# A change to a kernel

A Trainium2 kernel in raw Bass. Each change is traced through the code before it is run; then its result is given, and at the end why.

## The inputs

The reference program's inputs, by name, type and shape:

~~~text
x: float32 [1250, 1024]
src: int32 [20000]
dst: int32 [20000]
L0_gnn_W: float32 [1024, 1024]
L0_gnn_b: float32 [1024]
L0_mix_Wq: float32 [1024, 1024]
L0_mix_bq: float32 [1024]
L0_mix_Wk: float32 [1024, 1024]
L0_mix_bk: float32 [1024]
L0_mix_Wv: float32 [1024, 1024]
L0_mix_bv: float32 [1024]
L0_mix_Wo: float32 [1024, 1024]
L0_mix_bo: float32 [1024]
L0_mix_P: float32 [16, 64, 64]
L0_ffn_Wg: float32 [8, 1024, 128]
L0_ffn_Wu: float32 [8, 1024, 128]
L0_ffn_Wd: float32 [8, 128, 1024]
L0_ffn_Wr: float32 [1024, 8]
L0_ffn_temperature: float32 [1]
~~~

## The kernel

This version passes the check below. Parts that the changes do not touch are left out, as marked.

~~~python
from contextlib import ExitStack
import concourse.bass as bass
import numpy as np
from concourse import mybir
F32 = mybir.dt.float32
F32R = mybir.dt.float32r
F16 = mybir.dt.float16
I32 = mybir.dt.int32
ALU = mybir.AluOpType
ACT = mybir.ActivationFunctionType
AX_X = mybir.AxisListType.X
RMAX = bass.bass_isa.ReduceOp.max
P = 128
N = 1250
D = 1024
NT = (N + P - 1) // P
NP = NT * P
KC = D // P
W = D // 2
BANK = 512
HD = 64
E_EDGES = 20000
NCH = (E_EDGES + 4 * P - 1) // (4 * P) * 4
NEXP = 8
# ... lines 25 to 31 left out
NWIN = NP // WIN
# ... lines 33 to 39 left out
HALF = NT // 2
# ... lines 41 to 60 left out
    for hf in range(2):
# ... lines 62 to 72 left out
    for hf in range(2):
# ... lines 74 to 84 left out
OS = OH + 40960
# ... lines 86 to 89 left out
def gps_layer(nc, x, src, dst, wk_nat, wq_nat, pbd, bk_col, bq_col, wv_pan, bv, wh_pan, bh, wo_t, bo,
              wgu_pan, wd_pan, wr_t, temp, out):
    ctx = ExitStack()
    with ctx:
        def at(name, shape, dt, off):
            return nc.alloc_sbuf_tensor_at(name, shape, dt, offset=off)
        def sem(name):
            return ctx.enter_context(nc.semaphore(name))
# ... lines 98 to 109 left out
        mr_d = dram("mr_d", [2, P, KC, W])
        mt_d = dram("mt_d", [4, 2, P, 4, W])
        c_d = dram("c_d", [NT, P, NP])
# ... lines 113 to 117 left out
        (ident, wr, wrs, zlog, wexp, dis, vscale, tmp_t, flag, degi, lnw, stats0, bqf) = lay_out((
            ("ident", [P, P], F32), ("wr", [P, KC * NEXP], F32), ("wrs", [P, KC, 2 * NEXP], F32R),
            ("zlog", [P, NT * NEXP], F32), ("wexp", [P, NT * NEXP], F32), ("dis", [P, NT], F32),
            ("vscale", [P, NT], F32), ("tmp_t", [P, 2], F32), ("flag", [P, 1], I32), ("degi", [P, 2], F32),
            ("lnw", [P, 2, 20], F32), ("stats0", [P, NT, 12], F32), ("bqf", [P, KC], F32)), OC, TOP)
# ... lines 123 to 164 left out
        mixR = [at(f"mix{k}R", [P, W], F32, OS + 8192 + 2048 * k) for k in range(4)]
        mixL = [at(f"mix{k}L", [P, W], F32R, OS + 8192 + 2048 * k) for k in range(4)]
        mixH = at("mixH", [P, W], F32R, OS)
        own = at("own", [P, 4, P], F32, OS + 2048)
# ... lines 169 to 175 left out
        cR = [at(f"cR{k}", [P, NT, P], F32, off) for k, off in enumerate(coff)]
        cL = [at(f"cL{k}", [P, NT, P], F32R, off) for k, off in enumerate(coff)]
        cH = [at(f"cH{k}", [P, NT, P], F32R, off + 5120) for k, off in enumerate(coff)]
        xz = [[at(f"xz{h}{k}", [P, W], F32, OS + 8192 * h + 2048 * k) for k in range(2)] for h in range(2)]
# ... lines 180 to 186 left out
        guR = at("guR", [P, 2, 2, KC, P], F32, OW1)
        guL = at("guL", [P, 2, 2, KC, P], F32R, OW1)
        guH = at("guH", [P, 2, 2, KC, P], F32R, OW1 + 16384)
# ... lines 190 to 194 left out
        wdH = [at(f"wd{q}H", [P, 4, W], F32R, off) for q, off in enumerate(
            (OW0, OW0 + 16384, OH, OH + 16384, OX + 20480, OW1, OW1 + 16384))]
        wdL = [at(f"wd{q}L", [P, 4, W], F32R, off) for q, off in enumerate(
            (OW0 + 8192, OW0 + 24576, OH + 8192, OH + 24576, OX + 28672, OW1 + 8192, OW1 + 24576))]
        hx_off = ((OS, OS + 8192, OS + 4096), (OS + 2048, OS + 6144, OX + 36864))
        hxH = [[at(f"hx{s}{k}H", [P, 4, P], F32R, off) for k, off in enumerate(hx_off[s])] for s in range(2)]
        hxL = [[at(f"hx{s}{k}L", [P, 4, P], F32R, off + 2048) for k, off in enumerate(hx_off[s])] for s in range(2)]
# ... lines 202 to 212 left out
        def by4(rows):
            return rows.rearrange("q (k n) -> q k n", k=4)
# ... lines 215 to 230 left out
        def ob(d):
            first, last, room = next(load for load in O_LOADS if load[0] <= d < load[1])
            room += d - first
            return ob_few[:, room, :] if room < 4 else ob_many[:, room - 4, :] if room < 12 else ob_fifth[:]
        def ob_in(d):
            n = next(n for n, load in enumerate(O_LOADS) if load[0] <= d < load[1])
            return in_o[O_LANDING[n]], 16 * O_LANDING[:n + 1].count(O_LANDING[n]) + (16, 16, 16, 16, 112, 96)[O_LANDING[n]]
        def x1_rows(hf, t):
            if hf == 0 and t < HALF:
                return by4(rows4[:, t, :] if t < 4 else row5[:])
            return tokens(0, hf, t)
        def room(s, d):
            if s:
                return by4(ob(d))
            return x1_rows(*down_out(d))
        def room_in(s, d):
            if s:
                return ob_in(d)
# ... lines 249 to 255 stand in the diff
        def bank(b, n=BANK):
            return ps[:, b * BANK:b * BANK + n]
        def job_bank(name):
            return bank(2 + JOB[name] % 3)
        def t1_bank(t, h):
            return bank(6 + h if t == 1 else h)
        PAIR = ((0, 1), (5, 6), (2, 3), (4, 7))
        D_BANK = (0, 1, 5, 6, 2, 3, 4, 7)
        def down_bank(group, r):
            return bank(D_BANK[(group * HALF + r) % 8])
# ... lines 266 to 277 left out
        m_st = [sem(f"m_st{k}") for k in range(2)]
        in_bh = sem("in_bh")
        deg_way = sem("deg_way")
# ... lines 281 to 287 stand in the diff
        in_wb = [sem(f"in_wb{k}") for k in range(2)]
        in_gu = [[sem(f"in_gu{k}_{g}") for g in range(2)] for k in range(2)]
        in_d = [sem(f"in_d{k}") for k in range(2)]
        wd_st = [sem(f"wd_st_{part}") for part in ("hi", "lo")]
# ... lines 292 to 334 left out
        c_own = sem("c_own")
# ... lines 336 to 342 left out
        t2_done = sem("t2_done")
        x2h = sem("x2h")
        x2l = sem("x2l")
# ... lines 346 to 352 left out
        gu_hi = sem("gu_hi")
        gu_lo = sem("gu_lo")
# ... lines 355 to 358 left out
        wd_mix = sem("wd_mix")
        wd_hi = sem("wd_hi")
        wd_lo = sem("wd_lo")
# ... lines 362 to 393 left out
        def _(sp):
# ... lines 395 to 448 left out
            for t in range(NT):
                for w in WINDOWS.get(NT + t, ()):
# ... lines 451 to 473 left out
            def store_m(g, h):
# ... lines 475 to 479 left out
                sp.dma_start(mr_d[h, :, g, :], mR[:, k % 2, :]).then_inc(m_st[k % 2], 16)
# ... lines 481 to 513 left out
            sp.wait_ge(*made(("q", 23)))
            load_panel(1, wh_pan[1])
            for p in range(2):
# ... lines 517 to 533 stand in the diff
                    source = mt_d[q - 2, part] if 2 <= q < 6 else m_d[q // 6, part, :, blocks, :]
                    sp.dma_start((mwH, mwL)[part][q % 2][:].bitcast(F32), source).then_inc(in_w[0][2 * (q % 2) + part], 16)
            def load_q(t):
                sp.wait_ge(*made(("h", 1, t)))
                cols = slice(t * P, (t + 1) * P)
# ... lines 539 to 571 stand in the diff
                sp.dma_start(room(0, d), by4(source)).then_inc(room_in(0, d)[0], 16)
            def load_c(i):
                t, before = i % NT, C_BEFORE[i]
# ... lines 575 to 577 left out
                sp.dma_start(cR[C_ROOM[i]][:], c_d[:, :, t * P:(t + 1) * P].rearrange("c q r -> q c r"))\
# ... lines 579 to 581 left out
            sp.wait_ge(wd_st[0], 256)
            sp.wait_ge(wd_st[1], 256)
            sp.dma_start(rows4[:], x[0:4, :, 0:W].rearrange("t q n -> q t n")).then_inc(in_o[4], 16)
            load_row(4)
            for q in range(2, 7):
                sp.wait_ge(d_mm, HALF * (q - 1))
                load_mix_panel(q)
# ... lines 589 to 592 left out
            sp.wait_ge(own_st, 160)
# ... lines 594 to 603 left out
            def store_sums(i):
                hf, t = i // NT, i % NT
                sp.wait_ge(a_dr, i + 1)
                sp.dma_start(by4(x1_d[t][:, hf * W:(hf + 1) * W]), x1_rows(hf, t)).then_inc(x1_st[t % 4], 16)
            def load_gu(e):
# ... lines 609 to 611 left out
                for g in range(2):
                    source = wgu_pan[e // 4, g].rearrange("q (k n) -> q k n", n=W)[:, :, e % 4 * P:(e % 4 + 1) * P]
                    sp.dma_start(guR[:, p, g], source).then_inc(in_gu[p][g], 16)
# ... lines 615 to 639 left out
            def load_down(k, rows_half, cols_half, landing):
                source = wd_pan[cols_half].rearrange("q (k n) -> q k n", n=W)[:, 4 * rows_half:4 * rows_half + 4, :]
                sp.dma_start(wdq[k][:], source).then_inc(in_d[landing // 5], 16)
            def store_down(k, part):
                sp.wait_ge((wd_hi, wd_lo)[part], 16 + k + 1)
                sp.dma_start(wd_d[MADE[k] - 2, part], (wdH, wdL)[part][1][:].bitcast(F32)).then_inc(wd_st[part], 16)
# ... lines 646 to 648 left out
            def make_panels(n):
# ... lines 650 to 657 left out
                if n == 8:
                    store_down(1, 1)
                    sp.wait_ge(wd_st[0], 256 + 32)
# ... lines 661 to 669 left out
                if n == 14:
# ... lines 671 to 673 left out
                    sp.wait_ge(wd_st[1], 256 + 80)
# ... lines 675 to 692 left out
            sp.wait_ge(wd_st[0], 256 + 80)
# ... lines 694 to 719 left out
        def _(pool):
            pool.memset(ident[:], 0.0).then_inc(ident_ok, 1)
            pool.wait_ge(ident_ok, 1)
            pool.affine_select(out=ident[:], in_=ident[:], compare_op=ALU.not_equal, fill=1.0, base=0,
# ... lines 724 to 758 left out
            for w in range(NWIN):
# ... lines 760 to 762 left out
                pool.tensor_tensor(acc[:], acc[:], cw[:, w % 3, :], ALU.add).then_inc(acc_step, 1)
# ... lines 764 to 774 left out
            for j in range(24):
# ... lines 776 to 780 left out
                    pool.wait_ge(dg_max, 1)
                    pool.partition_all_reduce(degi[:, 1:2], degi[:, 0:1], P, RMAX).then_inc(dg_max, 1)
                if j in (15, 17, 19, 21):
# ... lines 784 to 796 stand in the diff
                for n in range(4 * k, 4 * k + 4):
                    room_of = MIX_MADE[n % 4][0]
                    pool.wait_ge(wd_mix, 4 * k + 4)
# ... lines 800 to 805 stand in the diff
                pool.wait_ge(u_ok, 2 * HALF * s + (0, HALF, 0)[g] + r + 1)
                earlier = u3(s, r) if g == 1 else u2[s][:, r]
                pool.tensor_tensor(room(s, d), room(s, d), earlier, ALU.add).then_inc(o_sum, 1)
            for d in range(HALF, 2 * NT):
                add_earlier(0, d)
            def add_bias(d):
                pool.wait_ge(d_dr, d + 1)
                pool.tensor_tensor(room(0, d), room(0, d), by4(bob[:, W:D]), ALU.add).then_inc(x_in[1], 1)
# ... lines 814 to 825 left out
            def gu_low(e):
                p = e % 2
                for g in range(2):
                    pool.wait_ge(gu_hi, 2 * e + g + 1)
                    pool.tensor_tensor(guL[:, p, g], guR[:, p, g], guH[:, p, g].bitcast(F32), ALU.subtract)\
                        .then_inc(gu_lo, 1)
            def mixed_panel(k):
# ... lines 833 to 839 stand in the diff
                pool.wait_ge(wd_hi, 16 + k + 1)
                if 1 <= k < 5:
                    pool.wait_ge(wd_st[1], 256 + 16 * k)
                if k:
                    pool.wait_ge(wd_mix, 16 + (0, 1, 2, 3, 4, 4, 4)[k])
                pool.tensor_tensor(wdL[low][:], wdq[source][:], wdH[high][:].bitcast(F32), ALU.subtract).then_inc(wd_lo, 1)
# ... lines 846 to 870 left out
        def _(act):
# ... lines 872 to 885 left out
            def x_hi(t, h):
                act.wait_ge(t1_done, 2 * t + h + 1)
                act.activation(xnH[:, 4 * h:4 * h + 4, t * P:(t + 1) * P],
                               t1_bank(t, h).rearrange("q (k n) -> q k n", k=4), ACT.Copy).then_inc(xh_done, 1)
            def panel_hi(k, piece, use):
                kcs = slice(2 * piece, 2 * piece + 2)
                act.wait_ge(in_w[k][piece], 16 * use)
                act.activation(wH[k][:, kcs, :], wR[k][:, kcs, :], ACT.Copy).then_inc(pan_hi, 1)
            def fold_high(f, kc):
                name = ("fold", f, kc)
                act.wait_ge(*made(name))
                act.activation(wH[(1, 1, 0, 1)[f]][:, kc, :], job_bank(name), ACT.Copy).then_inc(fold_hi, 1)
# ... lines 898 to 912 left out
            for t in range(NT):
# ... lines 914 to 920 left out
                if t == 1:
                    act.wait_ge(bias_mm, 1)
                    folded = bank(5, 2 * KC).rearrange("q (c k) -> q k c", k=2)
                    act.activation(bkf[:], folded[:, 0, :], ACT.Copy).then_inc(bias_ev, 1)
                    act.activation(bqf[:], folded[:, 1, :], ACT.Copy, scale=1.0 / HD ** 0.5).then_inc(bias_ev, 1)
                if t == 2:
                    act.wait_ge(bias_mm, 2)
                    act.activation(fbr[:], bank(5)[0:KC, P:2 * P], ACT.Copy).then_inc(bias_ev, 1)
                if 1 <= t <= KC:
                    fold_high(0, t - 1)
            def window_out(w):
# ... lines 932 to 935 left out
                act.activation(cw[:, w % 3, :], bank(6 + w % 2, SRCG), ACT.Copy).then_inc(win_out, 1)
# ... lines 937 to 940 left out
            for s in range(NT, 4 * NT):
# ... lines 942 to 946 left out
                for w in WINDOWS.get(s, ()):
# ... lines 948 to 962 left out
            def wo_high(g):
# ... lines 964 to 966 left out
                act.activation(woH[g % 2][:], woR[g % 2][:], ACT.Copy).then_inc(wo_hi, 1)
            def m_high(g, h):
# ... lines 969 to 972 left out
                act.activation(mH[:, k % 2, :], job_bank(name), ACT.Copy).then_inc(m_hi, 1)
            for j in range(24):
                if j == 0:
# ... lines 976 to 980 left out
                    act.activation(kvH[:, 0:4, :], kvF0[:], ACT.Copy).then_inc(kv_hi, 1)
                    act.wait_ge(kvf, 4)
                    act.activation(kvH[:, 4:8, :], kvF1[:], ACT.Copy).then_inc(kv_hi, 1)
# ... lines 984 to 998 left out
            def h_high(hf, t):
# ... lines 1000 to 1002 left out
                act.activation(target, source, ACT.Copy, scale=dis[:, t:t + 1]).then_inc(h_hi, 1)
            for c in range(3):
                act.wait_ge(q_st[c], 16 * KC)
# ... lines 1006 to 1012 stand in the diff
                act.activation(mixH[:], mixR[MIX_MADE[n % 4][0]][:], ACT.Copy).then_inc(wd_hi, 1)
            def token_high(s, i):
                q, r = divmod(i, HALF)
                if q in (0, 1, 4) and s == 0:
                    act.wait_ge(in_q[q // 4], 32 * HALF)
# ... lines 1018 to 1024 left out
                if s == 0 and i == 0:
                    act.wait_ge(own_st, 160)
                    act.wait_ge(wd_st[0], 256)
                    act.wait_ge(wd_lo, 16)
                if s == 0 and i == 1:
                    act.wait_ge(wd_st[1], 256)
# ... lines 1031 to 1034 left out
                if i >= 3:
                    act.wait_ge(d_mm, 7 * HALF * s + i - 2)
                act.activation(hxH[s][i % 3][:], hx_source(s, i), ACT.Copy).then_inc(hx_hi, 1)
# ... lines 1038 to 1053 stand in the diff
                    first_product_out(0, i - 3)
            def count_high(i):
                k = C_ROOM[i]
                act.wait_ge(in_c[i % 4], 16 * (i // 4 + 1))
                act.activation(cH[k][:], cR[k][:], ACT.Copy).then_inc(c_hi, 1)
            def x2_hi(t, h):
                act.wait_ge(t2_done, 2 * t + h + 1)
# ... lines 1061 to 1067 stand in the diff
            def ln2_out(t):
                act.wait_ge(x1s, NT + X2_STEPS * (t + 1))
                if t >= 2:
                    act.wait_ge(t2_done, 2 * (t - 1))
# ... lines 1072 to 1099 stand in the diff
                if k == 0:
                    act.wait_ge(c_lo, 2 * NT)
                act.wait_ge(a_done, 2 * NT)
                act.activation(zTs[:, first * P:last * P], bank((4, 7, 4)[k])[0:2 * NEXP, 0:(last - first) * P],
                               ACT.Copy).then_inc(z_out, 1)
            z_evac(0)
            z_evac(1)
# ... lines 1107 to 1113 stand in the diff
                act.wait_ge(gate_mm, n + 1)
                if n >= 2:
                    act.wait_ge(prod_step, 2 * (n - 2) + 2)
                act.activation(sil[:, n % 2, 0:cols], bank(PAIR[n % 4][0], cols), ACT.Silu).then_inc(silu_done, 1)
# ... lines 1118 to 1126 stand in the diff
                    act.wait_ge(wd_mix, 16 + k)
                if k in (1, 3, 4):
                    act.wait_ge(wd_st[0], 256 + 16 * k)
                if k == 6:
                    act.wait_ge(wd_st[0], 256 + 80)
                if k:
                    act.wait_ge(wd_lo, 16 + (k if k < 6 else 5))
                act.activation(wdH[target][:], wdq[source][:], ACT.Copy).then_inc(wd_hi, 1)
# ... lines 1135 to 1140 left out
            act.activation(wT[:], bank(4)[0:NT * NEXP, 0:P], ACT.Copy).then_inc(wT_out, 1)
            gate(0)
            for n in range(24):
                e, c = n // 3, n % 3
# ... lines 1145 to 1151 stand in the diff
                    token_high(1, n - 20)
            for i in range(2, 7 * HALF):
                token_high(1, i)
# ... lines 1155 to 1157 left out
        def _(dve):
# ... lines 1159 to 1163 left out
            def refine(value, y, t, out_y, step, s):
# ... lines 1165 to 1168 left out
                dve.tensor_scalar(t, t, -0.5, 1.5, ALU.mult, ALU.add).then_inc(step, 1)
# ... lines 1170 to 1172 left out
            def refine_row(value, y, t, out_y, step, s):
                dve.tensor_scalar(t, y, y, value, ALU.mult, ALU.mult).then_inc(step, 1)
                dve.wait_ge(step, s + 1)
                dve.tensor_scalar(t, t, -0.5, 1.5, ALU.mult, ALU.add).then_inc(step, 1)
# ... lines 1177 to 1179 left out
            def ln1_stats(t):
# ... lines 1181 to 1187 left out
                dve.tensor_scalar(st[:, 14:15], st[:, 13:14], EPS, None, ALU.add).then_inc(ln_step, 1)
# ... lines 1189 to 1204 left out
            def v_out(hf, t):
# ... lines 1206 to 1211 left out
                dve.tensor_tensor(vst[:, t, :], job_bank(name), bvb[:], ALU.add).then_inc(ev, 1)
            def k_out(hf, t):
# ... lines 1214 to 1219 left out
                dve.tensor_tensor(ktmp[:, t % 2, :], job_bank(name), kbb[:], ALU.add).then_inc(ev, 1)
# ... lines 1221 to 1330 left out
            def kv_out(hf):
# ... lines 1332 to 1335 left out
                for k in range(2):
                    own = slice(k * HD, (k + 1) * HD)
                    dve.tensor_copy(target[own, :, own], bank(5, 4 * HD).rearrange("q (g m) -> q g m", g=4)[own, :, :])\
                       .then_inc(kvf, 1)
            for s in range(NT, 4 * NT):
# ... lines 1341 to 1344 left out
                for portion in PORTIONS.get(s, ()):
# ... lines 1346 to 1368 left out
            for j in range(24):
# ... lines 1370 to 1373 left out
                if j == 0:
                    for hf in range(2):
                        own = slice(4 * hf, 4 * hf + 4)
                        dve.wait_ge(kv_hi, hf + 1)
                        dve.tensor_tensor(kvL[:, own, :], (kvF0, kvF1)[hf][:], kvH[:, own, :].bitcast(F32), ALU.subtract)\
                           .then_inc(kv_lo, 1)
                if j == 1:
                    dve.wait_ge(deg_mm, 1)
                    dve.tensor_scalar(drow[:], bank(6)[0:4, 0:SRCG], 1.0, None, ALU.add).then_inc(dg, 1)
# ... lines 1383 to 1392 left out
            def h_out(hf, t):
# ... lines 1394 to 1397 left out
                dve.tensor_tensor(htmp[:, t % 2, :], job_bank(name), bhb[:, hf * W:(hf + 1) * W], ALU.add)\
                   .then_inc(ev, 1)
            def h_low(hf, t):
                dve.wait_ge(h_hi, hf * NT + t + 1)
                if hf == 0:
                    low, high, source = hL0[:, t, :], hH0[:, t, :], htmp[:, t % 2, :]
                else:
                    cols = slice(t * P, (t + 1) * P)
                    low, high = xnL[:, 0:4, cols], xnH[:, 0:4, cols]
                    source = htmp[:, t % 2, :].rearrange("q (k n) -> q k n", k=4)
                dve.scalar_tensor_tensor(out=low, in0=source, scalar=dis[:, t:t + 1], in1=high.bitcast(F32),
                                         op0=ALU.mult, op1=ALU.subtract).then_inc(h_lo, 1)
            def token_low(s, i):
                dve.wait_ge(hx_hi, 7 * HALF * s + i + 1)
# ... lines 1412 to 1417 stand in the diff
            def third_sum(s, r):
                dve.tensor_tensor(tokens(s, 0, r + HALF), tokens(s, 0, r), tokens(s, 0, r + HALF), ALU.subtract).then_inc(hs, 1)
            def fourth_sum(s, r):
                dve.tensor_tensor(tokens(s, 1, r), tokens(s, 1, r), hs2[s][:, r], ALU.subtract).then_inc(hs, 1)
            def result(s, d, group):
# ... lines 1423 to 1426 left out
                dve.tensor_tensor(room(s, d), by4(down_bank(group, d % HALF)), room(s, d), ALU.add).then_inc(d_dr, 1)
            def product_out(s, j):
# ... lines 1429 to 1434 left out
                elif q == 2:
                    dve.wait_ge(p1_out, HALF * s + r + 1)
                    dve.tensor_tensor(u2[s][:, r], by4(down_bank(1, r)), u2[s][:, r], ALU.add).then_inc(u_ok, 1)
                elif q == 3:
                    dve.wait_ge(u_ok, 2 * HALF * s + r + 1)
                    dve.tensor_tensor(u3(s, r), by4(down_bank(2, r)), u2[s][:, r], ALU.add).then_inc(u_ok, 1)
# ... lines 1441 to 1459 left out
            for hf in range(2):
                for t in range(NT):
                    if hf and t == NT - 1:
                        token_low(0, 0)
# ... lines 1464 to 1470 stand in the diff
                dve.wait_ge(d_dr, t + 1)
                dve.tensor_tensor(x1_rows(0, t), x1_rows(0, t), by4(bob[:, 0:W]), ALU.add).then_inc(x_in[0], 1)
            def add_sums(i):
# ... lines 1474 to 1476 left out
                dve.scalar_tensor_tensor(out=x1_rows(hf, t), in0=by4(bank(5 + i % 2)), scalar=dis[:, t:t + 1],
                                         in1=x1_rows(hf, t), op0=ALU.mult, op1=ALU.add).then_inc(a_dr, 1)
# ... lines 1479 to 1482 left out
            def ln2(t):
# ... lines 1484 to 1487 left out
                dve.tensor_scalar(st[:, 14:15], st[:, 13:14], EPS, None, ALU.add).then_inc(x1s, 1)
# ... lines 1489 to 1495 left out
            def x2_low(t):
                for h in range(2):
                    dve.wait_ge(x2h, 2 * t + h + 1)
                    if h:
                        dve.wait_ge(x1_st[t % 4], 16 * (X1_HALVES[t % 4] + t // 4 + 1))
# ... lines 1501 to 1520 stand in the diff
                rs[0] += 1
                dve.wait_ge(rt, rs[0])
# ... lines 1523 to 1529 left out
            sums = bank(7, 2 * NT * NEXP).rearrange("q (t k e) -> q t k e", t=NT, k=2)
            route(dve.tensor_copy(by_tile(zlog[:]), sums[:, :, 0, :]))
            route(dve.tensor_tensor(by_tile(zlog[:]), by_tile(zlog[:]), sums[:, :, 1, :], ALU.add))
# ... lines 1533 to 1535 left out
            route(dve.tensor_scalar(r_inh, r_inh, 1.0, None, ALU.add))
            route(dve.reciprocal(r_inh, r_inh))
            route(dve.tensor_scalar(r_dist, r_inh, CENTER, None, ALU.subtract))
            route(dve.tensor_scalar(r_c, r_inh, -1.0, CENTER, ALU.mult, ALU.add))
# ... lines 1540 to 1545 left out
            route(dve.tensor_reduce(r_s, by_tile(r_w), AX_X, ALU.add))
# ... lines 1547 to 1551 left out
            for k in range(2):
# ... lines 1553 to 1557 left out
                if k == 0:
                    route(dve.tensor_copy(r_mask, r_eq))
                    route(dve.scalar_tensor_tensor(out=r_c, in0=r_eq, scalar=-2.0, in1=r_c, op0=ALU.mult,
                                                   op1=ALU.add))
            route(dve.tensor_tensor(r_mask, r_mask, r_eq, ALU.add))
            route(dve.tensor_tensor(r_fb, r_fb, r_mask, ALU.mult))
            def normalise(m):
                route(dve.tensor_reduce(r_s, by_tile(m), AX_X, ALU.add))
# ... lines 1566 to 1570 left out
            route(dve.tensor_scalar(r_none, r_none, -1.0, 1.0, ALU.mult, ALU.add))
            route(dve.tensor_tensor(by_tile(r_w), by_tile(r_w), spread(r_none), ALU.mult))
            route(dve.tensor_tensor(r_w, r_w, r_fb, ALU.add))
# ... lines 1574 to 1576 left out
            def product(n):
# ... lines 1578 to 1583 left out
                dve.tensor_tensor(prd[:, n % 2, 0:cols], bank(PAIR[n % 4][1], cols), wB[n % 2][:, 0:cols], ALU.mult)\
# ... lines 1585 to 1598 left out
        def _(pe):
# ... lines 1600 to 1602 left out
            def transposes(t):
                pe.wait_ge(xn_done, t + 1)
                for h in range(2):
# ... lines 1606 to 1609 left out
                    for k in range(4):
                        kc = 4 * h + k
                        mm = pe.transpose(t1_bank(t, h)[:, k * P:(k + 1) * P], xn[:, t % 2, kc * P:(kc + 1) * P], ident[:])
                    mm.then_inc(t1_done, 1)
# ... lines 1614 to 1616 left out
            def rows(name, t, w, ready=None):
                free_bank(name)
                target, cols = job_bank(name), slice(t * P, (t + 1) * P)
                for kc in range(KC):
# ... lines 1621 to 1626 left out
                    mm = pe.matmul(target, xnL[:, kc, cols], wH[w][:, kc, :], start=False, stop=(kc == KC - 1))
                mm.then_inc(mm_done, 1)
            def fold(f, kc):
# ... lines 1630 to 1632 left out
                for g in range(4):
                    mm = pe.matmul(job_bank(name)[:, g * P:(g + 1) * P], foldin[:, n % 2, g, :],
                                   pbd_s[:, f % 2 * 4 + g, :], start=True, stop=True)
                mm.then_inc(mm_done, 1)
            def folded_biases():
                pe.wait_ge(in_const, 48)
                for c in range(KC):
                    mm = pe.matmul(bank(5)[:, 2 * c:2 * c + 2], pbd_s[:, c, :], bkq[:, :, c], start=True, stop=True)
                mm.then_inc(bias_mm, 1)
            def folded_row():
                pe.wait_ge(bias_ev, 2)
                pe.transpose(bank(5)[0:KC, P:2 * P], bkf[:], ident[:]).then_inc(bias_mm, 1)
            def chunk_windows():
                pe.wait_ge(edge_step, EDGE_MIN)
                for a, m in enumerate((d5F, dmin)):
                    pe.transpose(bank(6)[:, 2 * a * P:2 * a * P + P], m[:, 0:P], ident[:])
                    mm = pe.transpose(bank(6)[0:NCH - P, 2 * a * P + P:2 * a * P + 2 * P], m[:, P:NCH], ident[:])
                mm.then_inc(range_mm, 1)
            def window_chunks():
                pe.wait_ge(edge_step, EDGE_IN)
                for j in range(2):
                    for a in range(2):
                        col = (2 * j + a) * P
                        mm = pe.transpose(bank(7)[0:NWIN, col:col + P], cx[:, a, j, :], ident[:])
                mm.then_inc(range_mm, 1)
            def range_row():
                pe.wait_ge(edge_step, EDGE_PAIR)
                pe.wait_ge(bias_ev, 3)
                for j in range(2):
                    mm = pe.matmul(bank(5)[0:1, j * NWIN:(j + 1) * NWIN], first2[:, j:j + 1], ident[0:NWIN, 0:NWIN],
                                   start=True, stop=True)
                mm.then_inc(range_mm, 1)
            def products(t, terms, kcs):
                target, cols = job_bank(("v", 0, t)), slice(t * P, (t + 1) * P)
                for x_half, w_half in terms:
                    for kc in kcs:
# ... lines 1669 to 1677 left out
                        mm = pe.matmul(target, (xnH if x_half == "h" else xnL)[:, kc, cols],
                                       (wH if w_half == "H" else wL)[0][:, kc, :],
                                       start=((x_half, w_half, kc) == ("h", "H", 0)), stop=last)
                        if last:
                            mm.then_inc(mm_done, 1)
# ... lines 1683 to 1739 left out
            def kv(hf, t):
# ... lines 1741 to 1743 left out
                for g in range(4):
                    for k in range(2):
                        head = slice(g * P + k * HD, g * P + (k + 1) * HD)
                        mm = pe.matmul(bank(5)[k * HD:(k + 1) * HD, g * HD:(g + 1) * HD], vst[:, t, head],
                                       ktmp[:, t % 2, head], start=(t == 0 and g == 0), stop=(t == NT - 1 and g == 3),
                                       tile_position=(0, k * HD))
                mm.then_inc(kv_done, 1)
# ... lines 1751 to 1767 left out
            def columns(name, m, c, w):
# ... lines 1769 to 1771 left out
                for kc in range(KC):
                    pe.matmul(target, wH[w][:, kc, block_cols], xnH[:, kc, first:last], start=(kc == 0), stop=False)
                    pe.matmul(target, wH[w][:, kc, block_cols], xnL[:, kc, first:last], start=False, stop=False)
                    mm = pe.matmul(target, wL[w][:, kc, block_cols], xnH[:, kc, first:last], start=False,
                                   stop=(kc == KC - 1))
                mm.then_inc(mm_done, 1)
# ... lines 1778 to 1787 left out
            def degrees():
                pe.wait_ge(acc_step, NWIN)
                pe.matmul(bank(6)[0:4, 0:SRCG], qmask[:], acc[:], start=True, stop=True).then_inc(deg_mm, 1)
# ... lines 1791 to 1827 left out
            def seven_products(s, q, r):
# ... lines 1829 to 1833 left out
                elif r == 0 and q < 2:
                    pe.wait_ge(wd_lo, 16 + 6 + q)
# ... lines 1836 to 1840 left out
                for k in range(4):
                    hi, lo = hxH[s][i % 3][:, k, :], hxL[s][i % 3][:, k, :]
                    high, low = panel_hi[:, k, :], panel_lo[:, k, :]
                    pe.matmul(target, hi, high, start=(opens and k == 0), stop=False, skip_group_check=not opens)
                    pe.matmul(target, hi, low, start=False, stop=False, skip_group_check=not opens)
                    mm = pe.matmul(target, lo, high, start=False, stop=(k == 3), skip_group_check=not opens)
                mm.then_inc(d_mm, 1)
            def aggregate(i):
                hf, k = i // NT, C_ROOM[i]
                def h_rows(high, c):
                    if hf == 0:
                        return (hH0 if high else hL0)[:, c, :]
                    return (xnH if high else xnL)[:, 0:4, c * P:(c + 1) * P]
                target = bank(5 + i % 2) if hf == 0 else bank(5 + i % 2).rearrange("q (k n) -> q k n", k=4)
# ... lines 1855 to 1867 left out
                for c in range(NT):
                    mm = pe.matmul(target, cH[k][:, c, :], h_rows(False, c), start=False, stop=(c == NT - 1))
                mm.then_inc(a_done, 1)
# ... lines 1871 to 1881 stand in the diff
                cols, n = slice(first * P, last * P), (last - first) * P
                target = bank((4, 7, 4)[k])
                pe.wait_ge(x2l, 2 * last)
# ... lines 1885 to 1888 left out
                for kc in range(KC):
                    pe.matmul(target[0:2 * NEXP, 0:n], wrs[:, kc, :], x2H(kc)[:, cols], start=(kc == 0), stop=False)
                    mm = pe.matmul(target[0:NEXP, 0:n], wrs[:, kc, 0:NEXP], x2L(kc)[:, cols], start=False,
                                   stop=(kc == KC - 1))
                mm.then_inc(z_mm, 1)
            def logits(k):
                first, last = ((0, 4), (4, 7), (7, 10))[k]
                pe.wait_ge(z_out, 2 if k == 0 else k + 1)
                for t in range(first, last):
                    mm = pe.transpose(bank(7)[:, 2 * t * NEXP:2 * (t + 1) * NEXP], zTs[:, t * P:(t + 1) * P],
                                      ident[0:2 * NEXP, 0:2 * NEXP])
                mm.then_inc(zs_mm, 1)
# ... lines 1901 to 1911 left out
            def expert(n, g):
                e, c = n // 3, n % 3
                p, (first, last) = e % 2, CHUNKS[c]
                target = bank(PAIR[n % 4][g], last - first)
# ... lines 1916 to 1920 left out
                for kc in range(KC):
                    high, low = guH[:, p, g, kc, :], guL[:, p, g, kc, :]
                    pe.matmul(target, high, x2H(kc)[:, first:last], start=(kc == 0), stop=False)
                    pe.matmul(target, high, x2L(kc)[:, first:last], start=False, stop=False)
                    mm = pe.matmul(target, low, x2H(kc)[:, first:last], start=False, stop=(kc == KC - 1))
                mm.then_inc((gate_mm, up_mm)[g], 1)
            router(0)
# ... lines 1928 to 1933 stand in the diff
            logits(1)
            expert(0, 1)
# ... lines 1936 to 1940 left out
            pe.transpose(bank(4)[0:NT * NEXP, 0:P], wexp[:], ident[:]).then_inc(wT_mm, 1)
# ... lines 1942 to 1971 left out
def kernel(**inputs):
# ... lines 1973 to 1977 left out
    for k, a in enumerate(_layouts(np, **{name: np.asarray(a) for name, a in inputs.items()})):
# ... lines 1979 to 1985 left out
~~~

## The check

Each version is built for the chip and then run in the instruction-level simulator with its race detector on. The run must end, and the outputs must be finite and agree with the reference within bounds. A version can fail by a data race, a semaphore race, a deadlock, NaN or inf, wrong values, a read of memory that it has not written, or a refusal by the build. The simulator fills memory that was never written with NaN and refuses most reads of bytes that still belong to an earlier tile. The race detector takes semaphore waits and drains, with what follows from them, as order. Queue order serves between TensorE's matmuls and transposes, except in the row-tile case below; on another engine it does not order a compute instruction's write after an earlier compute instruction's read, whatever the distance. It also counts as data races, when nothing orders them, two engines on one PSUM bank and 32-partition quadrant, reads included; two matmuls from different row tiles of one tiling mode into one bank and quadrant; and two Pool instructions in which different Q7 cores both read or both write the same 16 partitions, the cores being counted from each operand's start partition. A wait on an engine's compute instruction covers its earlier compute instructions. Most reads of SBUF or PSUM bytes last written under another tensor's name are refused, padding included.

## Change 1, to the kernel above

~~~diff
--- before.py
+++ after.py
@@ -249,7 +249,7 @@
             g, r = divmod(d, HALF)
             return ((in_o[4], 32), (in_o[5], 80), (in_o[4], 112), (in_o[r], 16) if r < 4 else (in_o[5], 96))[g]
         MADE = (6, 3, 2, 5, 4, 0, 1)
-        MIX_MADE = ((1, 3), (0, 2), (2, 4), (3, 5))
+        MIX_MADE = ((1, 3), (3, 5), (0, 2), (2, 4))
         def down_out(d):
             return (0, d) if d < NT else (1, (d - HALF) % NT)
         ps = nc.alloc_psum_tensor("ps", [P, 8 * BANK], F32)
@@ -281,7 +281,8 @@
         in_q = [sem(f"in_q{k}") for k in range(2)]
         in_c = [sem(f"in_c{k}") for k in range(4)]
         in_bo = sem("in_bo")
-        in_own = sem("in_own")
+        in_own = [sem(f"in_own{k}") for k in range(4)]
+        in_mix = [sem(f"in_mix{k}") for k in range(4)]
         own_st = sem("own_st")
         x1_st = [sem(f"x1_st{k}") for k in range(4)]
         wx_st = sem("wx_st")
@@ -517,17 +518,10 @@
                 sp.wait_ge(m_st[p], 48 * KC)
             for c in range(3):
                 sp.wait_ge(q_st[c], 16 * KC)
-            def load_mix_blocks(k):
-                if k:
-                    sp.wait_ge(wd_st[1], 64 * k)
-                for j, (h, g) in enumerate(((0, k), (1, k), (0, k + 4), (1, k + 4))):
-                    sp.dma_start(mixR[j][:], mr_d[h, :, g, :]).then_inc(in_d[0], 16)
-            def store_mix_block(n):
-                k, (j, q) = n // 4, MIX_MADE[n % 4]
-                sp.wait_ge(wd_hi, n + 1)
-                sp.dma_start(mt_d[q - 2, 0, :, k, :], mixH[:].bitcast(F32)).then_inc(wd_st[0], 16)
-                sp.wait_ge(wd_lo, n + 1)
-                sp.dma_start(mt_d[q - 2, 1, :, k, :], mixL[j][:].bitcast(F32)).then_inc(wd_st[1], 16)
+            def load_mix_block(k, j):
+                sp.dma_start(mixR[j][:], mr_d[j % 2, :, k + j // 2 * 4, :]).then_inc(in_mix[j], 16)
+            def load_own(t):
+                sp.dma_start(own[:, t % 4, :], c_d[t, :, t * P:(t + 1) * P]).then_inc(in_own[t % 4], 16)
             def load_mix_panel(q):
                 blocks = slice(0 if q == 0 else 4, 4 if q == 0 else 8)
                 for part in range(2):
@@ -539,33 +533,36 @@
                 for k in range(2):
                     sp.dma_start(qR[k][:, :, cols], qT_d[4 * k:4 * k + 4, :, cols].rearrange("k q n -> q k n"))\
                       .then_inc(in_q[t // HALF], 16)
-            def own_counts(k, load):
-                for t in range(4 * k, min(4 * k + 4, NT)):
-                    counts = c_d[t, :, t * P:(t + 1) * P]
-                    if load:
-                        sp.dma_start(own[:, t % 4, :], counts).then_inc(in_own, 16)
-                    else:
-                        sp.wait_ge(c_own, t + 1)
-                        sp.dma_start(counts, own[:, t % 4, :]).then_inc(own_st, 16)
             for w in range(NWIN - 3, NWIN):
                 sp.wait_ge(c_st[w % 3], 16 * (w // 3 + 1))
-            for k in range(3):
-                if k:
-                    sp.wait_ge(own_st, 64 * k)
-                own_counts(k, True)
-                load_mix_blocks(k)
-                own_counts(k, False)
-                for n in range(4 * k, 4 * k + 4):
-                    store_mix_block(n)
+            for j in (3, 1, 0, 2):
+                load_mix_block(0, j)
+            for t in range(4):
+                load_own(t)
+            for n in range(16):
+                k, (j, q) = n // 4, MIX_MADE[n % 4]
+                sp.wait_ge(wd_hi, n + 1)
+                sp.dma_start(mt_d[q - 2, 0, :, k, :], mixH[:].bitcast(F32)).then_inc(wd_st[0], 16)
+                if n % 4 and k < 3:
+                    sp.wait_ge(wd_st[1], 16 * n)
+                    load_mix_block(k + 1, MIX_MADE[n % 4 - 1][0])
+                if 1 <= n <= NT - 4:
+                    sp.wait_ge(own_st, 16 * n)
+                    load_own(n + 3)
+                sp.wait_ge(wd_lo, n + 1)
+                sp.dma_start(mt_d[q - 2, 1, :, k, :], mixL[j][:].bitcast(F32)).then_inc(wd_st[1], 16)
+                if n < NT:
+                    sp.wait_ge(c_own, n + 1)
+                    sp.dma_start(c_d[n, :, n * P:(n + 1) * P], own[:, n % 4, :]).then_inc(own_st, 16)
+                if n % 4 == 3 and k < 3:
+                    sp.wait_ge(wd_st[1], 16 * (n + 1))
+                    load_mix_block(k + 1, j)
             sp.wait_ge(*made(("h", 0, NT - 1)))
-            for q in range(2):
-                load_mix_panel(q)
-            load_mix_blocks(3)
-            for n in range(12, 16):
-                store_mix_block(n)
-                load_q(n - 12)
-            for t in range(4, NT):
+            load_mix_panel(0)
+            for t in range(NT - 1):
                 load_q(t)
+            load_mix_panel(1)
+            load_q(NT - 1)
             def load_row(d):
                 hf, t = down_out(d)
                 source = x[t][:, hf * W:(hf + 1) * W]
@@ -784,13 +781,10 @@
                     panel_lo(0, ((j - 15) // 2,))
             panel_lo(1)
             for k in range(4):
-                if k < 3:
-                    pool.wait_ge(in_own, 16 * min(4 * k + 4, NT))
-                for t in range(4 * k, min(4 * k + 4, NT)):
-                    pool.tensor_tensor(own[:, t % 4, :], own[:, t % 4, :], ident[:], ALU.add).then_inc(c_own, 1)
-                pool.wait_ge(in_d[0], 64 * (k + 1))
                 for n, (first, second, target, op) in enumerate(((3, 1, 1, ALU.subtract), (1, 0, 0, ALU.add),
                                                                  (3, 0, 3, ALU.subtract), (2, 0, 2, ALU.subtract))):
+                    for j in ((3, 1), (0,), (), (2,))[n]:
+                        pool.wait_ge(in_mix[j], 16 * (k + 1))
                     if n in (1, 2):
                         pool.wait_ge(wd_mix, 4 * k + n)
                     pool.tensor_tensor(mixR[target][:], mixR[first][:], mixR[second][:], op).then_inc(wd_mix, 1)
@@ -800,6 +794,9 @@
                     pool.wait_ge(wd_hi, n + 1)
                     pool.tensor_tensor(mixL[room_of][:], mixR[room_of][:], mixH[:].bitcast(F32), ALU.subtract)\
                         .then_inc(wd_lo, 1)
+                    if n < NT:
+                        pool.wait_ge(in_own[n % 4], 16 * (n // 4 + 1))
+                        pool.tensor_tensor(own[:, n % 4, :], own[:, n % 4, :], ident[:], ALU.add).then_inc(c_own, 1)
             def add_earlier(s, d):
                 g, r = d // HALF - 1, d % HALF
                 pool.wait_ge(*room_in(s, d))
@@ -833,7 +830,7 @@
                 first, second, target, op = ((0, 1, 1, ALU.subtract), (1, 2, 1, ALU.add), (0, 1, 0, ALU.subtract),
                                              (0, 1, 1, ALU.subtract))[k]
                 if k != 2:
-                    pool.wait_ge(in_d[0], 256 + 16 * (2, 3, 3, 4)[k])
+                    pool.wait_ge(in_d[0], 16 * (2, 3, 3, 4)[k])
                 pool.tensor_tensor(wdq[target][:], wdq[first][:], wdq[second][:], op).then_inc(wd_mix, 1)
             def panel_low(k):
                 source, high, low = ((0, 1, 1), (1, 1, 1), (1, 1, 1), (0, 1, 1), (1, 1, 1), (1, 0, 0), (3, 1, 1))[k]
@@ -1006,7 +1003,7 @@
             for p in range(2):
                 act.wait_ge(m_st[p], 48 * KC)
             def mix_high(n):
-                act.wait_ge(wd_mix, 4 * (n // 4) + (1, 2, 4, 3)[n % 4])
+                act.wait_ge(wd_mix, 4 * (n // 4) + (1, 3, 3, 4)[n % 4])
                 if n:
                     act.wait_ge(wd_lo, n)
                     act.wait_ge(wd_st[0], 16 * n)
@@ -1038,16 +1035,18 @@
             def first_product_out(s, r):
                 act.wait_ge(d_mm, 7 * HALF * s + r + 1)
                 act.activation(u2[s][:, r], by4(down_bank(0, r)), ACT.Copy).then_inc(p1_out, 1)
+            MIX_AT = {3: (0, 1), 4: (2, 3), 6: (4,), 7: (5, 6), 8: (7,), 9: (8,), 10: (9, 10), 11: (11,), 12: (12,),
+                      13: (13, 14), 14: (15,)}
             for hf in range(2):
                 for t in range(NT):
                     if hf == 0 and t < 4:
                         panel_hi(1, t, 1)
-                    if 3 <= NT * hf + t < 19:
-                        mix_high(NT * hf + t - 3)
                     if hf and t == NT - 1:
                         token_high(0, 0)
                         token_high(0, 1)
                     h_high(hf, t)
+                    for n in MIX_AT.get(NT * hf + t, ()):
+                        mix_high(n)
             for i in range(2, 7 * HALF):
                 token_high(0, i)
                 if 3 <= i < 3 + HALF:
@@ -1061,7 +1060,7 @@
                 if h:
                     act.wait_ge(x1_st[t % 4], 16 * X1_HALVES[t % 4])
                 target = (x2H0[:, :, t * P:(t + 1) * P], xnH[:, 4:8, t * P:(t + 1) * P])[h]
-                act.activation(target, bank(2 + h).rearrange("q (k n) -> q k n", k=4), ACT.Copy).then_inc(x2h, 1)
+                act.activation(target, by4(bank(2 * (t % 2) + h)), ACT.Copy).then_inc(x2h, 1)
             def ln2_sqrt(t):
                 act.wait_ge(x1s, NT + X2_STEPS * t + 3)
                 act.activation(lnw[:, t % 2, 15:16], lnw[:, t % 2, 14:15], ACT.Sqrt).then_inc(ln_sqrt, 1)
@@ -1072,28 +1071,28 @@
                 for h in range(2):
                     act.activation(by4(xz[h][t % 2]), x1_rows(h, t), ACT.Identity, scale=lnw[:, t % 2, 18:19],
                                    bias=lnw[:, t % 2, 19:20]).then_inc(x2n, 1)
-            def gu_high(e):
+            def gu_high(e, g):
                 p = e % 2
-                for g in range(2):
-                    act.wait_ge(in_gu[p][g], 16 * (e // 2 + 1))
-                    act.activation(guH[:, p, g], guR[:, p, g], ACT.Copy).then_inc(gu_hi, 1)
+                act.wait_ge(in_gu[p][g], 16 * (e // 2 + 1))
+                act.activation(guH[:, p, g], guR[:, p, g], ACT.Copy).then_inc(gu_hi, 1)
             count_high(0)
             count_high(1)
             for i in range(2 * NT):
                 t = i - NT
-                if t >= 3:
-                    for h in range(2):
-                        x2_hi(t - 3, h)
+                if t >= 2:
+                    x2_hi(t - 2, 0)
+                if t >= 0:
+                    ln2_sqrt(t)
+                if t >= 2:
+                    x2_hi(t - 2, 1)
                 if i + 2 < 2 * NT:
                     count_high(i + 2)
+                if t >= NT - 3 and t < NT - 1:
+                    gu_high(0, t - NT + 3)
                 if t >= 0:
-                    ln2_sqrt(t)
                     ln2_out(t)
-                if t == NT - 2:
-                    gu_high(0)
-            for t in (NT - 3, NT - 2):
-                for h in range(2):
-                    x2_hi(t, h)
+            for h in range(2):
+                x2_hi(NT - 2, h)
             def z_evac(k):
                 first, last = ((0, 4), (4, 7), (7, 10))[k]
                 act.wait_ge(z_mm, k + 1)
@@ -1107,7 +1106,8 @@
             for h in range(2):
                 x2_hi(NT - 1, h)
             z_evac(2)
-            gu_high(1)
+            for g in range(2):
+                gu_high(1, g)
             def gate(n):
                 c = n % 3
                 cols = CHUNKS[c][1] - CHUNKS[c][0]
@@ -1118,9 +1118,9 @@
             def panel_high(k):
                 source, target = ((0, 1), (1, 1), (1, 1), (0, 1), (1, 1), (1, 0), (3, 1))[k]
                 if k == 0:
-                    act.wait_ge(in_d[0], 256 + 32)
+                    act.wait_ge(in_d[0], 32)
                 elif k == 5:
-                    act.wait_ge(in_d[0], 256 + 80)
+                    act.wait_ge(in_d[0], 80)
                 elif k == 6:
                     act.wait_ge(in_d[1], 16)
                 else:
@@ -1145,7 +1145,8 @@
                 if n + 1 < 24:
                     gate(n + 1)
                 if c == 2 and e + 2 < NEXP:
-                    gu_high(e + 2)
+                    for g in range(2):
+                        gu_high(e + 2, g)
                 if n in (3, 4, 7, 9, 12, 15, 16):
                     panel_high((3, 4, 7, 9, 12, 15, 16).index(n))
                 if n in (20, 21):
@@ -1412,6 +1413,8 @@
                 dve.tensor_tensor(hxL[s][i % 3][:], hx_source(s, i), hxH[s][i % 3][:].bitcast(F32), ALU.subtract)\
                    .then_inc(hx_lo, 1)
             def first_sums(s, r):
+                if s == 0:
+                    dve.wait_ge(in_q[1], 32 * HALF)
                 dve.tensor_tensor(hs1[s][:, r], tokens(s, 0, r + HALF), tokens(s, 1, r + HALF), ALU.add).then_inc(hs, 1)
                 dve.wait_ge(hs, 4 * HALF * s + 2 * r + 1)
                 dve.tensor_tensor(hs2[s][:, r], hs1[s][:, r], tokens(s, 0, r), ALU.subtract).then_inc(hs, 1)
@@ -1464,7 +1467,6 @@
                         token_low(0, 1)
                     h_out(hf, t)
                     h_low(hf, t)
-            dve.wait_ge(in_q[1], 32 * HALF)
             seven_products(0)
             def add_bias(t):
                 dve.wait_ge(in_bo, 16)
@@ -1501,20 +1503,20 @@
                     cols = slice(t * P, (t + 1) * P)
                     low = (x2L0[:, :, cols], xnL[:, 4:8, cols])[h]
                     high = (x2H0[:, :, cols], xnH[:, 4:8, cols])[h]
-                    dve.tensor_tensor(low, bank(2 + h).rearrange("q (k n) -> q k n", k=4), high.bitcast(F32),
+                    dve.tensor_tensor(low, by4(bank(2 * (t % 2) + h)), high.bitcast(F32),
                                       ALU.subtract).then_inc(x2l, 1)
             add_bias(0)
             for i in range(2 * NT):
                 t = i - NT
-                if t >= 3:
-                    x2_low(t - 3)
                 add_sums(i)
                 if i + 1 < NT:
                     add_bias(i + 1)
                 sum_stats(i)
                 if t >= 0:
                     ln2(t)
-            for t in range(NT - 3, NT):
+                if t >= 2:
+                    x2_low(t - 2)
+            for t in range(NT - 2, NT):
                 x2_low(t)
             def route(ins):
                 ins.then_inc(rt, 1)
@@ -1871,11 +1873,11 @@
             def x2_transposes(t):
                 for h in range(2):
                     pe.wait_ge(x2n, 2 * t + h + 1)
-                    if t:
-                        pe.wait_ge(x2l, 2 * (t - 1) + h + 1)
+                    if t >= 2:
+                        pe.wait_ge(x2l, 2 * (t - 2) + h + 1)
                     for k in range(4):
                         kc = 4 * h + k
-                        mm = pe.transpose(bank(2 + h)[:, k * P:(k + 1) * P], xz[h][t % 2][:, k * P:(k + 1) * P], ident[:])
+                        mm = pe.transpose(bank(2 * (t % 2) + h)[:, k * P:(k + 1) * P], xz[h][t % 2][:, k * P:(k + 1) * P], ident[:])
                     mm.then_inc(t2_done, 1)
             def router(k):
                 first, last = ((0, 4), (4, 7), (7, 10))[k]
@@ -1928,6 +1930,7 @@
             router(1)
             pe.wait_ge(a_dr, 2 * NT)
             x2_transposes(NT - 1)
+            pe.wait_ge(x2l, 2 * (NT - 1))
             expert(0, 0)
             logits(0)
             router(2)
~~~

### Trace

1. The hunks, in the diff's order.
 - `MIX_MADE` is reordered.
 - `in_own` becomes four semaphores, and `in_mix[4]` is new.
 - SP: loads per mix block and per own tile, one 16-trip loop over `wd_hi`, `wd_lo`, `wd_st`, `c_own`, `own_st`, then `load_q` and mix panels 0 and 1 in another order.
 - Pool: waits on `in_mix`, and own adds placed inside the low loop.
 - `in_d[0]` thresholds lose 256.
 - ACT: `mix_high` thresholds and `MIX_AT`; x2 reads move to banks `2*(t%2)+h`; `gu_high(e, g)` is split and moved; the second loop is reordered.
 - DVE: the `in_q[1]` wait moves into `first_sums`, and `x2_low` moves.
 - PE: x2 banks and waits change, with one new wait before `expert(0, 0)`.

2. Does the reorder keep the panel mapping? Old pairs are 1→3, 0→2, 2→4, 3→5; new pairs are the same, visited as blocks 1, 3, 0, 2. `load_mix_block(k, j)` reads `mr_d[j % 2, :, k + j // 2 * 4, :]`, giving (0,k), (1,k), (0,k+4), (1,k+4), as before. It closes.

3. Pool sums for group k: op 0 writes mix1 from 3 and 1; op 1 writes mix0 from 1 and 0; op 2 writes mix3 from 3 and 0; op 3 writes mix2 from 2 and 0. Blocks 3 and 1 are awaited at op 0, 0 at op 1, 2 at op 3, so every operand has landed. The waits `4 * k + n` for n = 1, 2 order op 1 after op 0 and op 2 after op 1. Op 3 reads mix0, already ordered by the second wait. `mix_high` takes mix1 at 1, mix3 at 3, mix0 at 3, mix2 at 4; each is at or after its writer. In-place lows wait for `4 * k + 4`, so no sum still reads the block.

4. Reload of a mix block. At n=1 SP waits `wd_st[1]` ≥ 16, when only low store 0 has been issued, then reloads mix1. At n=2 it waits for 32 and reloads mix3; at n=3, 48 and mix0; at the tail of n=3, 64 and mix2. A middle trip, n=6, waits for 96 after six low stores and reloads mix3 for k=2. n=11 ends with 192 and mix2 for k=3; n=12 to 15 reload nothing. Each threshold is the whole issued count, which is the Trainium skill's DMA page requirement for a full increment. Store 0 itself waited on `wd_lo`, whose instruction follows all four sums and the ACT read of that block. `in_mix[j]` gets one load per group, and the next is issued only after Pool passed the earlier wait, so no other increment meets it.

5. mixH: ACT's `mix_high(n)` waits `wd_lo` n and `wd_st[0]` 16n; high store n needs `wd_hi` n+1. For n=15 that is 240, with 15 stores issued. It closes.

6. Own tiles: loads 0–3 come first. At n=1 SP waits `own_st` 16 and loads tile 4 into slot 0; n=6 waits 96 and loads tile 9 into slot 1. Pool at n=4 waits `in_own[0]` 32; at n=9 `in_own[1]` 48 (tiles 1, 5, 9). SP stores tile n after `c_own` n+1. The total is 160, matching `act.wait_ge(own_st, 160)`. The `c_st` waits still precede the first load.

7. Can this loop hang? `MIX_AT` names 0 to 15 once each, at indices 3 to 14. Pool reaches group 0 after `panel_lo(1)`; `panel_hi(1, 3, 1)` precedes `mix_high(0)` at index 3. `mix_high(1)` needs low 0, which needs all four loads, issued before SP's loop. `mix_high(4)` needs blocks 3 and 1 of group 1, issued at n=2 and n=1. `token_high(0, 0)` at index 19 needs 16 lows and 256 on `wd_st[0]`; all are produced by then. No cycle appears.

8. `load_q`: tiles 0–8, then panel 1, then tile 9 after `made(("h", 1, 9))`. DVE at the last h trip waits for `token_low(0, 0)`, hence `in_q[0]`, which needs tiles 0–4 only. Both panels still follow `made(("h", 0, NT - 1))`. `first_sums` is the first DVE reader of `tokens(s, 0, r + HALF)` shown, and it waits `in_q[1]` itself; `third_sum` reads the same tokens later, with its call site left out.

9. `in_d[0]`: formerly 16 mix loads gave 256; now none do. Pool's 32, 48, 64 and ACT's 32, 80 match landings 0–4 alone.

10. x2 banks. Even t uses 0 and 1, odd t uses 2 and 3. `x2_transposes(t)` waits `x2l` ≥ 2(t−2)+h+1: for t=2, 1 and 2; for t=9, 15 and 16. That low was ordered after the ACT high by `x2h`, so both readers of the bank are done. Banks 0 and 1 held down products; `x2n` for t=0 follows DVE's LN2, after all its `result` reads. Aggregation stays in 5 and 6, routing in 4 and 7. `expert(0, 0)` writes bank 0, where t=8 stood: `pe.wait_ge(x2l, 2 * (NT - 1))` is 18, both lows of t=8. Bank 1 is covered too. Expert 2 takes banks 2 and 3 after `router(2)`, which waits 20.

11. Does the new x2 order lock? ACT at t runs high(t−2,0), sqrt(t), high(t−2,1), a count, ln2_out(t). DVE runs ln2(t) and then low(t−2). Sqrt needs only the early part of ln2. Transposes t−2 need ln2_out(t−2) and low(t−4), both an iteration or more back. After the loop, ACT runs x2_hi(8) before `z_evac(0)`; router 0 and 1 need only 8 and 14. High(9) needs transpose 9, which needs low 7. It closes.

12. Reuse of lnw and xz: ln2_out(t) waits `t2_done` 2(t−1) for xz. DVE's low(t−3) ends iteration t−1, and its `x2h` wait follows ln2_out(t−2), so lnw slot t%2 is free for t ≥ 3; t=2 had no such cover before either and its guard is in left-out lines. x2_hi(t,1) still waits the x1 stores, and x2_low(t,1) its own half's store.

13. `gu_high(0, 0)` now runs at t=7, before ln2_out(7). Could `in_gu[0][0]` depend on something after it? The last count, 19, is issued just before it, and sqrt(7) is done, so DVE reaches `a_dr` 19. A load waiting for `a_dr` 20 would lock, and so might one waiting for aggregation 19. The waits of `load_gu` and its call are left out, as is part of what else lies at OW1; nothing printed shows such a wait. `gu_hi` counts stay 2e+g+1.

14. Forecast: no printed line yields a fault. The riskiest new access is bank 0 by `expert(0, 0)`, closed by the added x2l wait of 18; the earlier gu step remains the open risk, as a hang or a reuse race. A pass is the likelier result.

Verdict before the run: it passes the check (chance of passing: 69 in 100).

### Result

The version passed the check. It also gave the right result on a Trainium2 chip.

## Why change 1 passed

A near version failed with a data race:

~~~text
PsumBankConflict: PSUM bank conflict (core 0): PE WRITE(ps) and the earlier Activation READ(ps) both use PSUM bank 0, partitions 0-31, and nothing orders them: the earlier instruction is Activation instruction #351 and engine PE is only synchronized with Activation instructions through #350.
Prior Instruction I-2517 : ACT Activation wait:S[t2_done]>=17 out=[dt.float32r@x2H0_174_set+1024:[[5120, 128], [1280, 4], [1, 128]]] in=[dt.float32@ps_set:[[4096, 128], [1, 512]], 0, 1, 0] func=ActivationFunctionType.Copy  update:S[x2h]++1
[cut]
~~~

From that version to this one:

~~~diff
--- before.py
+++ after.py
@@ -831,5 +831,5 @@
                                              (0, 1, 1, ALU.subtract))[k]
                 if k != 2:
-                    pool.wait_ge(in_d[0], 256 + 16 * (2, 3, 3, 4)[k])
+                    pool.wait_ge(in_d[0], 16 * (2, 3, 3, 4)[k])
                 pool.tensor_tensor(wdq[target][:], wdq[first][:], wdq[second][:], op).then_inc(wd_mix, 1)
             def panel_low(k):
@@ -1119,7 +1119,7 @@
                 source, target = ((0, 1), (1, 1), (1, 1), (0, 1), (1, 1), (1, 0), (3, 1))[k]
                 if k == 0:
-                    act.wait_ge(in_d[0], 256 + 32)
+                    act.wait_ge(in_d[0], 32)
                 elif k == 5:
-                    act.wait_ge(in_d[0], 256 + 80)
+                    act.wait_ge(in_d[0], 80)
                 elif k == 6:
                     act.wait_ge(in_d[1], 16)
@@ -1931,4 +1931,5 @@
             pe.wait_ge(a_dr, 2 * NT)
             x2_transposes(NT - 1)
+            pe.wait_ge(x2l, 2 * (NT - 1))
             expert(0, 0)
             logits(0)
~~~

The riskiest place is the hand-over of PSUM bank 0 from the x2 transposes to the first expert. Tile 8 is even, so `bank(2 * (t % 2) + h)` puts its halves in banks 0 and 1. `expert(0, 0)` writes bank `PAIR[0][0]`, which is bank 0.

Before the change, x2 used banks 2 and 3, and `x2_transposes(9)` waited for `x2l` 17 and 18. Now it waits only for 15 and 16, which is tile 7, and `router(1)` needs 14. The added `pe.wait_ge(x2l, 2 * (NT - 1))` waits for 18. `x2_low(8)` waited for `x2h` 17 and 18 first, so both ACT reads and both DVE reads of tile 8 are finished.

The near version lacks that line. Its reader waits for `t2_done` 17 and writes `x2H0` at +1024 = 8·128, which is `x2_hi(8, 0)`. The PE writer is likely `expert(0, 0)`; the message does not name it. `x2_transposes(9)` waits for `x2n` 20, the last `ln2_out(9)` instruction, which stands just before `x2_hi(8, 0)` on ACT: likely #350.

The rule, from the check and the Trainium skill's PSUM page: two engines on one bank and quadrant need an order. The near version's `256 +` waits on `in_d[0]` would likely hang later (not run), since landings 0 to 4 of `load_down` give only 80 if each is loaded once; its calls are left out.

The trace in hindsight. The forecast was right. Step 10 decided it: it names bank 0, tile 8 and the new wait of 18, the line whose absence the near version's message shows. 

Step 13 left open whether `gu_high(0, 0)` at t=7 could lock or meet a reuse race, because the waits of `load_gu` are left out; the pass settles that for the checker, and the chip run gave the right result. Step 12's guard for `lnw` at t=2 was assumed in left-out lines, and the pass reports no race there. Step 10's claim about the `result` reads also leaned on call sites that are left out. Step 9's removal of 256 agrees with the 16 mix loads that no longer raise `in_d[0]`.

To carry over. When a change double-buffers a PSUM stage into further banks and loosens its wait by one tile, check the next user of each added bank against the last tile left there, both its ACT and its DVE reader.
